# A change to a kernel

A Trainium2 kernel in raw Bass. Each change is traced through the code before it is run; then its result is given, and at the end why.

## The inputs

The reference program's inputs, by name, type and shape:

~~~text
x: float32 [4, 256, 256]
ctx_768: float32 [4, 4096, 192]
L0_xattn_Wq: float32 [256, 1024]
L0_xattn_Wk: float32 [192, 1024]
L0_xattn_Wv: float32 [192, 1024]
L0_xattn_Wo: float32 [1024, 256]
L0_xattn_bo: float32 [256]
L0_attn_q_w: float32 [256, 256]
L0_attn_k_w: float32 [256, 256]
L0_attn_v_w: float32 [256, 256]
L0_attn_Wq: float32 [16, 16, 16]
L0_attn_Wk: float32 [16, 16, 16]
L0_attn_g_w: float32 [256, 256]
L0_attn_g_b: float32 [256]
L0_attn_base_decay_logits: float32 [16, 16]
L0_attn_out_w: float32 [256, 256]
L0_attn_out_b: float32 [256]
L0_attn_ln_g: float32 [256]
L0_attn_ln_b: float32 [256]
L0_ffn_gate_w: float32 [8, 256]
L0_ffn_w1: float32 [8, 256, 256]
L0_ffn_b1: float32 [8, 256]
L0_ffn_w2: float32 [8, 256, 256]
L0_ffn_b2: float32 [8, 256]
L0_ffn_w3: float32 [8, 256, 256]
L0_ffn_b3: float32 [8, 256]
L0_ffn_sw1: float32 [512, 256]
L0_ffn_sw2: float32 [512, 256]
L0_ffn_sw3: float32 [256, 512]
~~~

## The kernel

This version passes the check below. Parts that the changes do not touch are left out, as marked.

~~~python
import concourse.bass as bass
from concourse import mybir
from contextlib import ExitStack
import math
F32 = mybir.dt.float32
F32R = mybir.dt.float32r
ALU = mybir.AluOpType
ACT = mybir.ActivationFunctionType
AX = mybir.AxisListType
P = 128
DM = 256
ROWS = 256
RT = ROWS // P
KEYS = 4096
# ... lines 15 to 17 left out
CH = 512
NC = KEYS // CH
# ... lines 20 to 23 left out
def cross_attention(nc, nb, top, d):
    ctx = ExitStack()
    with ctx:
# ... lines 27 to 35 left out
        KH = sb("KH", [P, 2, NC, CH], F32R)
        KL = sb("KL", [P, 2, NC, CH], F32R)
        V = sb("V", [P, NC * KT, QH * DH])
# ... lines 39 to 47 left out
        amx = sb("amx", [P, 2, RT, NC])
# ... lines 49 to 71 left out
        low_bank = lambda t: ps[:, 5 if t % NC == 0 else score_bank(t, 0), :]
# ... lines 73 to 91 left out
        out_ps, x_added = sem("out_ps"), sem("x_added")
        ln = norm_sems(sem, "n1")
        PER = 2 * NC
# ... lines 95 to 101 left out
        ROUNDS = [(None, None, None, None), (0, None, 1, 2), (None, 3, 4, None), (None, 5, 6, None), (7, None, 8, 9),
# ... lines 103 to 114 left out
        def wait_drained(eng, it, t, side):
            job = JOBS[t % PER]
            it = it - 1 if t < 0 else it
            if job[0] == "K":
                eng.wait_ge(k_lo, 2 * k_num(it, job) + side + 1)
            else:
                eng.wait_ge(v_sb, 2 * v_num(it, job) + side + 1)
# ... lines 122 to 227 left out
        def _(pe):
# ... lines 229 to 237 left out
            def project_k(slot, j, low, high, middle, after):
                for i, (w, c, t) in enumerate(PARTS):
                    for h, out in enumerate((low, high)):
# ... lines 241 to 245 left out
            def project_v(v, low, high, middle, after):
                for k in range(2):
                    keys = slice((2 * v + k) * P, (2 * v + k) * P + P)
                    for i, (c, w, t) in enumerate(PARTS):
                        for h, out in enumerate((low, high)):
# ... lines 251 to 272 left out
                            mm = pe.matmul(ps[:, first_bank + h, k * ROWS:k * ROWS + ROWS], keys_of[half(h), slot, c, keys],
                                           q[half(h), slot, :], start=False, stop=True, skip_group_check=True)
                mm.then_inc(s_ps, 1)
            def weighted_sum(pi, c, hf, slot, first, last):
                for k in range(2):
                    for h in range(2):
                        hd = 2 * pi + h
                        mm = pe.matmul(psO[half(h), :], V[:, c * KT + 2 * hf + k, hd * DH:hd * DH + DH], PR[:, slot, h, k, :],
                                       start=(first and hf == 0 and k == 0), stop=(last and hf == 1 and k == 1), skip_group_check=True)
                return mm
            def row_max():
                pe.matmul(psN, ones_r[:, :], diag[:, :, :].rearrange("p i n -> p (i n)"), start=True, stop=True).then_inc(nm_ps, 1)
            def row_sums(start):
                for h in range(2):
                    mm = pe.matmul(psL[half(h), :], ones_r[:, 0:DH].bitcast(F32), accf[:, h, :], start=start, stop=True, skip_group_check=True)
                mm.then_inc(l_ps, 1)
            def project_out(slot):
                for t in range(RT):
                    mm = pe.matmul(psX[:, t * DM:t * DM + DM], Otn[:, t * P:t * P + P], wo[:, slot, :], start=True, stop=True)
                mm.then_inc(out_ps, 1)
            pe.wait_ge(filled, 2)
            for i in range(4):
                pe.matmul(ps[:, 1, i * P:i * P + P], ones_r[:, :], ones_r[:, :], start=(i == 0), stop=(i == 3), skip_group_check=True)
            for i in range(2):
                mm = pe.matmul(psO[:, i * P:i * P + P], ones_r[:, :], ones_r[:, :], start=(i == 0), stop=(i == 1), skip_group_check=True)
            mm.then_inc(pv_done, 2)
            pe.wait_ge(xn_in, 16)
            pe.wait_ge(wq_in[0], 16)
            project_q(0)
            pe.wait_ge(wk_in[0], 128)
            def first_guess(n):
                if n == 0:
                    pe.wait_ge(q_ready, 1)
                else:
                    pe.wait_ge(g_max, n)
                guess(0, 0, n)
            for i, job in enumerate(FIRST_JOBS):
                before, mid = FIRST_ROUNDS[i] if i in FIRST_ROUNDS else (None, None)
                if i >= 2:
                    done = FIRST_JOBS[i - 2]
                    pe.wait_ge(k_lo if done[0] == "K" else v_sb, 2 * (4 * done[1] + done[2] if done[0] == "K" else done[1]) + 2)
                if before is not None:
                    first_guess(before)
                if job[0] == "K" and job[1] == 0:
                    pe.wait_ge(cready, job[2] + 1)
                if job == ("V", 0):
                    pe.wait_ge(wv_in, 128)
                if job == ("K", 1, 0):
                    pe.wait_ge(wk_in[1], 32)
                project(job, ps[:, 2 * (i % 2), :], ps[:, 6 if i % 2 == 0 else 3, :],
                        (lambda: first_guess(mid)) if mid is not None else (lambda: None))
            for n in (14, 15):
                first_guess(n)
            pe.wait_ge(filled, 4)
            def quad(it, b, g, last, final):
                for t in range(PER):
                    pi, s = t // NC, t % NC
                    p, T, c = it * 2 + pi, it * PER + t, CHUNK[t % NC]
                    nslot = 1 - pi
                    more = not (final and pi == 1)
                    rounds = ROUNDS[s] if more else (None,) * 4
                    def next_guess(n):
                        if n == 0:
                            pe.wait_ge(nm_sb, p + 1)
                            wait_drained(pe, it, t - 1, 0)
                        else:
                            pe.wait_ge(g_max, 16 * (p + 1) + n)
                        guess(p + 1, nslot, n)
                    def scores_of(t, hf):
                        c = CHUNK[t % NC]
                        pe.wait_ge(k_lo, 2 * (4 * p + job_of(c)) + side_of(c) + 1)
                        pe.wait_ge(seeded, 2 * (it * PER + t) + hf + 1)
                        if t % NC == 1 and hf == 0:
                            pe.wait_ge(seeded_h1, p + 1)
                        scores(pi, c, hf, score_bank(t, hf))
                    if s == 0:
                        pe.wait_ge(m_diag, p + 1)
                        row_max()
                        if more:
                            pe.wait_ge(wq_in[nslot], (it + 1 + pi) * 16)
# ... lines 353 to 366 stand in the diff
                    if has_job(t, final):
                        job = JOBS[t]
                        if t == 6:
                            pe.wait_ge(wk_in[0], 128 + 32 * (it + 1))
                        if t == 10:
                            pe.wait_ge(wk_in[1], 32 * (it + 2))
                        if t == 11:
                            pe.wait_ge(wv_in, 128 + 32 * (it + 1))
                        if last and job[0] == "K" and job[1] == 2:
# ... lines 376 to 383 stand in the diff
                                (lambda: next_guess(rounds[2])) if rounds[2] is not None else (lambda: None), rounds[0] is not None)
                    elif rounds[2] is not None:
                        next_guess(rounds[2])
                    if s < NC - 1:
                        scores_of(t + 1, 0)
                    if rounds[3] is not None:
                        next_guess(rounds[3])
                    if pi == 0:
                        pe.wait_ge(v_sb, 2 * (8 * it + 2 * job_of(c) + 1) + side_of(c) + 1)
                    if s == 0:
                        pe.wait_ge(o_sb, p + 1)
                    if s == 3:
                        pe.wait_ge(l_sb, p + 1)
                    for hf in range(2):
                        pe.wait_ge(p_ready, 2 * T + hf + 1)
                        mm = weighted_sum(pi, c, hf, pr_slot(t, hf), s == 0, s == NC - 1)
                    mm.then_inc(pv_done, 1)
                    if s == 2:
                        pe.wait_ge(fold_done, p + 1)
                        row_sums(False)
            loops(quad)
            pe.wait_ge(wo_in[0], (nb * NG + 1) * 32)
            pe.wait_ge(ot_ready, PAIRS + 1)
            project_out(0)
            pe.wait_ge(fold_done, PAIRS + 1)
            pe.wait_ge(o_sb, PAIRS + 1)
            row_sums(True)
            pe.wait_ge(wo_in[1], (nb * NG + 1) * 32)
            pe.wait_ge(ot_ready, PAIRS + 2)
            pe.wait_ge(x_added, PAIRS + 2)
            project_out(1)
        @block.scalar
        def _(act):
            norm_sqrt(act, ln, rs)
            act.wait_ge(wkraw_in, 16)
            act.activation(kh[:, 0, :], rawk, ACT.Copy).then_inc(whi, 1)
            copy_rows(act, ln, NR, lambda r: ps[:, r % 4, :], xnT_all)
            def context_hi(j, src):
                act.activation(C[:, 0:3, j * CH:j * CH + CH], src, ACT.Copy).then_inc(chi, 1)
            def keys_hi(slot, j, side, bank):
                act.activation(KH[:, slot, j + 4 * side, :], bank, ACT.Copy).then_inc(k_hi, 1)
            def max_diagonals():
                for i in range(2 * RT):
                    ins = act.activation(diag[:, i, :], ident[:, :], ACT.Copy, scale=nmx[:, i:i + 1])
                ins.then_inc(m_diag, 1)
            def seed(first_bank, row):
                act.activation(ps[:, first_bank:first_bank + 2, :].rearrange("p h (k n) -> p h k n", k=2),
                               row.unsqueeze(2).to_broadcast([P, 2, 2, ROWS]), ACT.Copy).then_inc(seeded, 1)
            act.wait_ge(craw_in[0], 64)
            context_hi(0, craw[:, :, :])
            act.wait_ge(wvraw_in, 16)
            act.activation(kl[:, 0, :], rawv, ACT.Copy).then_inc(whi, 1)
            act.wait_ge(craw_in[1], 64)
            context_hi(1, craw1)
            for i, job in enumerate(FIRST_JOBS):
                if job[0] == "K":
                    n = 4 * job[1] + job[2]
                    if job == ("K", 1, 0):
                        act.wait_ge(wk_st, 96)
                        act.wait_ge(wk_in[0], 128)
                    act.wait_ge(k_ps, n + 1)
                    for side in range(2):
                        keys_hi(job[1], job[2], side, ps[:, (2 * (i % 2), 6 if i % 2 == 0 else 3)[side], :])
                    if n < 2:
                        act.wait_ge(craw_in[0], 64 * n + 128)
                        context_hi(2 + n, craw[:, :, :])
            act.wait_ge(m_ready, 1)
            max_diagonals()
            act.wait_ge(k_lo, 12)
            act.wait_ge(v_sb, 8)
            def quad(it, b, g, last, final):
                for t in range(PER):
                    pi, s = t // NC, t % NC
                    p, T = it * 2 + pi, it * PER + t
                    nslot = 1 - pi
                    more = not (final and pi == 1)
                    job = JOBS[t] if has_job(t, final) else None
                    banks = [score_bank(t, hf) for hf in range(2)]
                    def weights(t, hf):
                        T, bank = it * PER + t, score_bank(t, hf)
# ... lines 464 to 479 left out
                    if s == NC - 1 and more:
                        act.wait_ge(m_ready, p + 2)
                        max_diagonals()
                    if s < NC - 1:
# ... lines 484 to 490 left out
                    if job is not None and job[0] == "K":
# ... lines 492 to 494 left out
                    if s < NC - 1:
                        if job is not None and s > 0:
# ... lines 497 to 509 left out
        def _(dve):
# ... lines 511 to 518 left out
                dve.tensor_copy(V[:, k:k + 2, :].rearrange("p a n -> p (a n)"), bank).then_inc(v_sb, 1)
            def drain(it, job, banks):
                for side in range(2):
                    if job[0] == "K":
                        dve.wait_ge(k_hi, 2 * k_num(it, job) + side + 1)
                        keys_lo(job[1] % 2, job[2], side, banks[side])
                    else:
                        if side == 0:
                            dve.wait_ge(v_ps, v_num(it, job) + 1)
                        copy_v(job[1] % 8, side, banks[side])
            def chunk_max(pair, n):
                dve.wait_ge(g_ps, 16 * pair + n + 1)
                c, t = CHUNK[n // 2], n % 2
                dve.tensor_reduce(amx[:, :, t, c], psG, AX.X, ALU.max).then_inc(g_max, 1)
            def negate_max(pair):
                dve.wait_ge(g_max, 16 * pair + 16)
                dve.tensor_reduce(nmx[:, :], amx[:, :, :, :].rearrange("p h t c -> p (h t) c"), AX.X, ALU.max, negate=True).then_inc(m_ready, 1)
            def split_q(slot, pair):
                dve.wait_ge(q_ps, pair + 1)
                dve.tensor_scalar(qh[:, slot, :], psQ, float(DH) ** -0.5, None, ALU.mult).then_inc(q_hi, 1)
                dve.wait_ge(q_hi, pair + 1)
                dve.scalar_tensor_tensor(out=ql[:, slot, :], in0=psQ, scalar=float(DH) ** -0.5, in1=qh[:, slot, :].bitcast(F32),
                                         op0=ALU.mult, op1=ALU.subtract).then_inc(q_ready, 1)
            def copy_o():
                dve.tensor_copy(Ou[:, :], psO).then_inc(o_sb, 1)
            def copy_l(pair):
                dve.wait_ge(l_ps, pair + 1)
                dve.tensor_copy(Otn[:, :], psL).then_inc(l_sb, 1)
            def invert_l(pair):
                dve.wait_ge(l_sb, pair + 1)
                dve.reciprocal(Otn[:, :], Otn[:, :]).then_inc(rl_ready, 1)
            def divide(pair):
                dve.wait_ge(rl_ready, pair + 1)
                dve.wait_ge(o_sb, pair + 1)
                dve.tensor_tensor(Otn[:, :], Ou[:, :], Otn[:, :], ALU.mult).then_inc(ot_ready, 1)
            def add_rows(slot, pair):
                dve.wait_ge(out_ps, pair + 1)
                dve.wait_ge(x_added, pair + 1)
                rows = x1[:, bass.ds(slot * RT, RT), :].rearrange("p o n -> p (o n)")
                dve.tensor_tensor(rows, psX, rows, ALU.add).then_inc(x_added, 1)
            dve.wait_ge(x_in, 16)
            norm_vector(dve, ln, NR, lambda r: xin[:, r, :], lambda r: x1[:, RT + r, :], st6, mv, rs)
            dve.wait_ge(whi, 1)
            dve.tensor_tensor(kh[:, 1, :], rawk, kh[:, 0, :].bitcast(F32), ALU.subtract).then_inc(wlo, 1)
            dve.wait_ge(chi, 1)
            context_lo(0, craw[:, :, :])
            dve.wait_ge(whi, 2)
            dve.tensor_tensor(kl[:, 1, :], rawv, kl[:, 0, :].bitcast(F32), ALU.subtract).then_inc(wlo, 1)
            dve.wait_ge(chi, 2)
            context_lo(1, craw1)
            split_q(0, 0)
            dve.wait_ge(ln["t_ps"], NR)
            dve.wait_ge(c_in, 32)
            dve.tensor_tensor(x1[:, RT:, :], xin, bo.unsqueeze(1).to_broadcast([P, NR, DM]), ALU.add).then_inc(init, 1)
            for i, job in enumerate(FIRST_JOBS):
                for n in FIRST_ROUNDS.get(i, ()):
                    chunk_max(0, n)
                if job == ("K", 1, 0):
                    dve.wait_ge(wv_st, 96)
                    dve.wait_ge(wv_in, 128)
                drain(0, job, [ps[:, 2 * (i % 2), :], ps[:, 6 if i % 2 == 0 else 3, :]])
                if i in (1, 4):
                    j = {1: 2, 4: 3}[i]
                    dve.wait_ge(chi, j + 1)
                    context_lo(j, craw[:, :, :])
            for n in (14, 15):
                chunk_max(0, n)
            negate_max(0)
            dve.wait_ge(filled, 4)
            dve.sem_inc(x_added, 1)
            def quad(it, b, g, last, final):
                for t in range(PER):
                    pi, s = t // NC, t % NC
                    p, T = it * 2 + pi, it * PER + t
                    more = not (final and pi == 1)
                    if s == 0:
                        dve.wait_ge(pv_done, T + 2)
                        dve.wait_ge(ot_ready, p + 1)
                        copy_o()
                        if more:
# ... lines 599 to 605 stand in the diff
                                        NM[:, 1:2, :].to_broadcast([P, 2, ROWS])).then_inc(seeded_h1, 1)
# ... lines 607 to 617 stand in the diff
                        drain(it, JOBS[t], [low_bank(t), psB])
                    if s == NC - 1:
                        divide(p)
                    if more and ROUNDS[s][3] is not None:
                        chunk_max(p + 1, ROUNDS[s][3])
                    if last and t - 1 in REFRESH:
                        j = REFRESH[t - 1]
                        dve.wait_ge(chi, b * 4 + 4 + j + 1)
                        context_lo(j, craw[:, :, :])
            loops(quad)
            dve.wait_ge(pv_done, PAIRS * NC + 2)
            dve.wait_ge(ot_ready, PAIRS + 1)
            copy_o()
            add_rows(nb, PAIRS)
            copy_l(PAIRS)
            invert_l(PAIRS)
            divide(PAIRS)
            add_rows(nb, PAIRS + 1)
            dve.wait_ge(x_added, PAIRS + 3)
        @block.gpsimd
        def _(pool):
            pool.memset(zero[:], 0.0)
            pool.memset(accf[:, :, :], 1.0)
            pool.memset(Otn[:, :], 0.0).then_inc(ot_ready, 1)
            pool.memset(x1[:, 0:RT, :], 0.0).then_inc(filled, 1)
            pool.memset(ones_r[:, :].bitcast(F32), 1.0).then_inc(filled, 1)
            pool.wait_ge(filled, 2)
            pool.sem_inc(filled, 2)
            pool.wait_ge(init, 1)
            pool.sem_inc(acc_done, 2)
            pool.sem_inc(fold_done, 1)
            def quad(it, b, g, last, final):
                for t in range(PER):
                    pi, s = t // NC, t % NC
                    p, T = it * 2 + pi, it * PER + t
                    flat = lambda a: a.rearrange("p h k n -> p (h k n)")
                    for hf in range(2):
                        pool.wait_ge(p_ready, 2 * T + hf + 1)
                        if s == 0 and hf == 0:
                            pool.wait_ge(fold_done, p + 1)
                            pool.tensor_tensor(flat(acc[:, :, :, :]), flat(PR[:, pr_slot(t, hf), :, :, :]),
                                               zero[:, 0:1].to_broadcast([P, 4 * ROWS]), ALU.add).then_inc(acc_done, 1)
                        else:
                            pool.wait_ge(acc_done, 2 * T + hf + 2)
                            pool.tensor_tensor(flat(acc[:, :, :, :]), flat(acc[:, :, :, :]), flat(PR[:, pr_slot(t, hf), :, :, :]), ALU.add).then_inc(acc_done, 1)
                    if s == NC - 1:
                        pool.wait_ge(acc_done, 2 * T + 4)
                        pool.wait_ge(l_ps, p + 1)
                        pool.tensor_tensor(accf[:, :, :], acc[:, :, 0, :], acc[:, :, 1, :], ALU.add).then_inc(fold_done, 1)
            loops(quad)
def norm_sems(sem, name):
    return {k: sem(f"{name}_{k}") for k in ("stats", "mean", "var", "sqrt", "rstd", "normed", "t_ps", "t_sb")}
def norm_vector(dve, s, tiles, src, dst, st6, mv, rs):
    for r in range(tiles):
        dve.bn_stats(st6[:, r, :], src(r)).then_inc(s["stats"], 1)
    norm_scale(dve, s, tiles, st6, mv, rs)
    for r in range(tiles):
        dve.tensor_scalar(dst(r), src(r), mv[:, r, 0:1], rs[:, r:r + 1], ALU.subtract, ALU.mult).then_inc(s["normed"], 1)
def norm_scale(dve, s, tiles, st6, mv, rs):
    for r in range(tiles):
        dve.wait_ge(s["stats"], r + 1)
        dve.bn_aggr(mv[:, r, :], st6[:, r, :]).then_inc(s["mean"], 1)
    dve.wait_ge(s["mean"], tiles)
    dve.tensor_scalar(rs[:], mv[:, :, 1], EPS, None, ALU.add).then_inc(s["var"], 1)
    dve.wait_ge(s["sqrt"], 1)
    dve.reciprocal(rs[:], rs[:]).then_inc(s["rstd"], 1)
    dve.wait_ge(s["rstd"], 1)
def norm_sqrt(act, s, rs):
    act.wait_ge(s["var"], 1)
    act.activation(rs[:], rs[:], ACT.Sqrt).then_inc(s["sqrt"], 1)
def transpose_rows(pe, s, tiles, src, bank, ident):
    for r in range(tiles):
        pe.wait_ge(s["normed"], r + 1)
        if r >= 4:
            pe.wait_ge(s["t_sb"], r - 3)
        for t in range(2):
            mm = pe.transpose(bank(r)[:, t * P:t * P + P], src(r)[:, t * P:t * P + P], ident[:, :])
        mm.then_inc(s["t_ps"], 1)
def copy_rows(act, s, tiles, bank, dst):
    for r in range(tiles):
        act.wait_ge(s["t_ps"], r + 1)
        act.activation(dst[:, :, r * P:r * P + P], bank(r)[:, 0:2 * P].rearrange("p (t n) -> p t n", t=2), ACT.Copy).then_inc(s["t_sb"], 1)
def tail(nc, nb, top, d, out):
    ctx = ExitStack()
    with ctx:
# ... lines 703 to 772 left out
        op_index = {op: k for k, op in enumerate(OPS)}
        def wait_loaded(eng, X):
            if X in (11, 12, 13):
                eng.wait_ge(wl_in[X - 11], 16)
            elif X in (14, 15):
# ... lines 778 to 845 left out
        def _(pe):
# ... lines 847 to 941 left out
            def product(X, a, m, src, src_split, bank):
# ... lines 943 to 947 left out
                for i, (w, x, t) in enumerate(passes):
# ... lines 949 to 1205 left out
        def _(dve):
# ... lines 1207 to 1262 left out
            def add_rows(hf):
                dve.wait_ge(lnb, HR * hf + HR)
                for r in rows(hf):
                    dve.wait_ge(scaled, r + 1)
                    dve.scalar_tensor_tensor(out=row(r), in0=u[:, r, :], scalar=st_b[2][:, r:r + 1], in1=row(r),
                                             op0=ALU.mult, op1=ALU.add).then_inc(x_done, 1)
# ... lines 1269 to 1310 left out
            def weigh_first(X):
# ... lines 1312 to 1314 left out
                elif X >= 2:
# ... lines 1316 to 1355 left out
            for n in range(3):
                for s in range(STEPS):
# ... lines 1358 to 1373 left out
                    if n == 2 and s == 5:
                        scale_rows(0)
                        add_rows(0)
# ... lines 1377 to 1415 left out
            add_rows(1)
# ... lines 1417 to 1517 left out
def layout(I, nb):
# ... lines 1519 to 1526 left out
    A["ctx"] = c.reshape(nb, P, 2, NC, CH).transpose(0, 3, 1, 2, 4)
# ... lines 1528 to 1544 left out
    for i, n in enumerate(("Wq", "Wk")):
# ... lines 1546 to 1579 left out
~~~

## The check

Each version is built for the chip and then run in the instruction-level simulator with its race detector on. The run must end, and the outputs must be finite and agree with the reference within bounds. A version can fail by a data race, a semaphore race, a deadlock, NaN or inf, wrong values, a read of memory that it has not written, or a refusal by the build. The simulator fills memory that was never written with NaN and refuses most reads of bytes that still belong to an earlier tile.

## Change 1, to the kernel above

~~~diff
--- before.py
+++ after.py
@@ -353,14 +353,15 @@
                             if last and pi == 1:
                                 pe.wait_ge(xn_in, (b + 2) * 16)
                             project_q(nslot)
+                        scores_of(t, 0)
+                    if rounds[0] is not None:
+                        next_guess(rounds[0])
+                    if s == 1:
                         pe.wait_ge(ot_ready, p + 1)
                         pe.wait_ge(wo_in[pi], (it + 1) * 32)
                         if has_job(t - 1, final):
                             wait_drained(pe, it, t - 1, 1)
                         project_out(pi)
-                        scores_of(t, 0)
-                    if rounds[0] is not None:
-                        next_guess(rounds[0])
                     scores_of(t, 1)
                     if rounds[1] is not None:
                         next_guess(rounds[1])
@@ -376,8 +377,10 @@
                             pe.wait_ge(cready, b * 4 + 4 + job[2] + 1)
                         if s == 0:
                             pe.wait_ge(q_ready, p + 2)
-                            pe.wait_ge(x_added, p + 2)
+                            wait_drained(pe, it, t - 1, 1)
                         else:
+                            if s == 1:
+                                pe.wait_ge(x_added, p + 2)
                             pe.wait_ge(p_ready, 2 * T + 1)
                             wait_drained(pe, it, t - 1, 1)
                         project(job, low_bank(t), psB,
@@ -599,7 +602,6 @@
                             split_q(1 - pi, p + 1)
                         dve.wait_ge(seeded, 2 * T + 2)
                         dve.tensor_copy(NM[:, :, :].rearrange("p h n -> p (h n)"), psN).then_inc(nm_sb, 1)
-                        add_rows((p + NC - 2) // NC, p)
                         dve.wait_ge(p_ready, 2 * T + 2)
                         dve.wait_ge(nm_sb, p + 1)
                         dve.tensor_copy(ps[:, score_bank(t, 1) + 1, :].rearrange("p (k n) -> p k n", k=2),
@@ -607,11 +609,15 @@
                     if s == 3:
                         copy_l(p)
                     if more:
-                        for n in ROUNDS[s][0:3]:
+                        for i, n in enumerate(ROUNDS[s][0:3]):
                             if n is not None:
                                 chunk_max(p + 1, n)
+                            if s == 1 and i == 0:
+                                add_rows((p + NC - 2) // NC, p)
                         if s == NC - 1:
                             negate_max(p + 1)
+                    elif s == 1:
+                        add_rows((p + NC - 2) // NC, p)
                     if s == NC - 1:
                         invert_l(p)
                     if has_job(t, final):
~~~

### Trace

1. Hunks in order.
 - PE, s == 0: `project_out(pi)` with its waits on `ot_ready`, `wo_in` and the side-1 drain moves to s == 1, after `rounds[0]`. `scores_of(t, 0)` stays at s == 0. Touches psX, Otn, wo, `out_ps`.
 - PE job: s == 0 waits for the previous side-1 drain in place of `x_added >= p + 2`; s == 1 gains that `x_added` wait.
 - DVE, s == 0: `add_rows` leaves.
 - DVE, s == 1: `add_rows` comes after the first entry of `ROUNDS[1]`, or alone when `more` is false. Touches psX, x1, `x_added`.

2. Where are the views? Their definitions are left out. Widths help: `psN` takes 4 × 128 columns and `psX` takes 2 × 256, a full 2 KiB bank each. `low_bank` at s == 0 is bank 5. The old code waited for the side-1 drain before `project_out` and for `x_added` before `project(job, low_bank(t), psB`, which points to psX sharing psB. The job's `q_ready` wait points to psQ in bank 5. `row_max` and `project_q` follow each other with no printed `nm_sb` wait, so psN lies elsewhere; `next_guess(0)` waits `nm_sb`, so psN lies in the guess banks.

3. Does the t = 0 job overwrite psB too early? Its new line is `wait_drained(pe, it, t - 1, 1)`. For a K job, side 1 of `k_lo` comes after `k_hi`, because `drain` waits `k_hi` first, so the ACT read is covered too. For a V job, `v_sb` is the DVE copy itself. The previous pair's psX reader finished at that pair's s == 1, before its job was allowed to write. For t = 0 the helper uses it - 1 and JOBS[15]; the initial jobs supply the first counts as far as printed (ACT waits `k_lo` 12 and `v_sb` 8). The numbering functions are left out, but the old guarded call used the same t - 1 argument.

4. Did the lost `x_added` wait protect another read at s == 0? Formerly it also implied copy_o, split_q and the NM copy.
 - psO: `pe.wait_ge(o_sb, p + 1)` precedes the weighted sum.
 - psQ: `q_ready` p + 2 remains on the job.
 - psN: `next_guess(0)` still waits `nm_sb` p + 1.
 - The seeded half: `seeded_h1` is awaited in `scores_of(t + 1, 0)`.
 Each has its own line.

5. Middle trip, p = 3, s == 1. PE issues guess 0 after `nm_sb` 4 and the side-0 drain of t - 1, then waits `ot_ready` 4, `wo_in` and the side-1 drain, and writes psX. `out_ps` becomes 4. DVE does `chunk_max(4, 0)`, then `add_rows` waits `out_ps` 4 and `x_added` 4 and raises the latter to 5. PE's job waits `x_added` 5 before it writes psB. Write, read, write are chained, so no bank 6-style overlap of PE and DVE in that shared bank remains.

6. Can that chain lock? DVE reaches s == 1 after `p_ready` 2T + 2 of s == 0 and the s == 0 drain. PE has by then issued `scores_of(t, 1)` and the s == 0 project; neither needs the moved addition. At s == 1 guess 0 precedes `project_out` on PE, just as `chunk_max` precedes `add_rows` on DVE. Guess 1 comes in the middle of the job, after `x_added`, and DVE takes chunk 1 after the addition. The orders agree.

7. Is Otn still intact at s == 1? Its next writer is `copy_l` at s == 3, which waits `l_ps` p + 1 from `row_sums` at s == 2. The Trainium skill's TensorE page states that matmuls start and complete in program order, so `project_out` has finished by then. The wo reload lines are left out.

8. First trip: p = 0 has `ot_ready` 1 from the Pool memset and `x_added` 1 from `dve.sem_inc`. `add_rows` raises it to 2, which the s == 1 job awaits as p + 2 = 2.

9. Last trip, `final and pi == 1`: rounds are all None, and the `elif s == 1` branch keeps the addition. If `has_job(8, final)` is false, does `project_out` at t = 9 lack a drain wait? At t = 8 PE waited `o_sb` p + 1; `copy_o` comes after every pi == 0 drain in the DVE's queue, so those reads precede it. The tail's `project_out(0)` waits `ot_ready` PAIRS + 1, from the final `divide` at s == 7, later on the DVE than the last `add_rows`.

10. In the final pi == 0 half, could a job at t = 2 run where t = 1 has none? Guess 2 at s == 1 waits `g_max` 16(p + 1) + 2, whose chunk_max follows `add_rows`. That also orders psX.

11. Weighing: counts of `out_ps` and `x_added` stay one per pair, each with one producer in the loop. The riskiest new access is the s == 1 psX write and the job after it; `pe.wait_ge(x_added, p + 2)` closes it. What is left open is the unseen DMA queue and the bank map. The forecast is a pass.

Verdict before the run: it passes the check (chance of passing: 88 in 100).

### Result

The version passed the check. It also gave the right result on a Trainium2 chip.

## Why change 1 passed

A near version deadlocked:

~~~text
DeadlockException: Deadlock detected!
simulate(): machine quiescent with 25 timeline(s) still parked — deadlock:
  core 0 I-139: parked on SemWait { wait: SyncWait { sync_type: semaphore, id: 149, ant_name: Some("out_ps"), wait_mode: sem_ge_imm, wait_value: Some(2), wait_reg: None }, receive_overhead_ns: 0 }
  core 0 I-1476: parked on SemWait { wait: SyncWait { sync_type: semaphore, id: 141, ant_name: Some("m_diag"), wait_mode: sem_ge_imm, wait_value: Some(2), wait_reg: None }, receive_overhead_ns: 29 }
[cut]
~~~

From that version to this one:

~~~diff
--- before.py
+++ after.py
@@ -615,8 +615,8 @@
                             if s == 1 and i == 0:
                                 add_rows((p + NC - 2) // NC, p)
+                        if s == NC - 1:
+                            negate_max(p + 1)
                     elif s == 1:
                         add_rows((p + NC - 2) // NC, p)
-                        if s == NC - 1:
-                            negate_max(p + 1)
                     if s == NC - 1:
                         invert_l(p)
~~~

The decisive line for the near version is the placement of `negate_max(p + 1)`. This version keeps it under `if more:`, beside the round loop, so it runs at `s == NC - 1`. The near version nests `if s == NC - 1` inside `elif s == 1`. With `NC` = 8 that test is never true, so only `negate_max(0)` raises `m_ready`, to 1.

At p = 0, s == 7, ACT runs `act.wait_ge(m_ready, p + 2)`, needs 2 and stops before `max_diagonals()`. PE then stops at `pe.wait_ge(m_diag, p + 1)` for p = 1: the message's I-1476, `m_diag` value 2. Behind that wait lies pair 1's `project_out(pi)`, so `out_ps` cannot reach 2, which I-139 awaits. The printed DVE has earlier waits in pair 1, so I-139's owner is likely a left-out block. The code gives this rule; the message fits it.

The moved output product could also have broken. PE takes guess 0, waits until DVE has drained psB where the previous step had a job, then writes psX; DVE takes chunk 0, then `add_rows`, in the same order. `pe.wait_ge(x_added, p + 2)` holds the s == 1 job until psX is read, if psX shares psB as the waits suggest. This version without that wait: not run.

The trace in hindsight. Steps 5 and 6 decided it: the p = 3 trip (`out_ps` 4, `x_added` 4 to 5, the job waiting for 5) and the matching order of guess 0, product, addition and guess 1 recount correctly. 

The trace never followed `negate_max`, `m_ready` and `m_diag`, the chain on which the near version hung, although the line stands as context in the edited block. Step 2 inferred the bank sharing from waits, since the views are left out. Steps 3 and 7 rested partly on left-out numbering and reload lines. For this version, the clean run with the race detector and the right result on the chip settle the doubts over the bank map and the unseen queue.

To carry over. When an added `elif` splits the loop body of an engine, check that each guarded statement nearby still sits in a branch its guard can reach, and follow the semaphore it raises to the engines that wait on it.
